# A change to a kernel

A Trainium2 kernel in raw Bass. Each change is traced through the code before it is run; then its result is given, and at the end why.

## The inputs

From the reference program:

~~~python
kernel_name = 'mk_adaln_ffn_d2_seqx_r4_7b3b1c'
~~~

The reference program's inputs, by name, type and shape:

~~~text
x: float32 [2, 1024, 256]
cond_64: float32 [2, 64]
mask_BxS_bf1: bool [2, 1024]
L0_cond_wt: float32 [8, 256]
L0_cond_wg: float32 [8, 64]
L0_cond_w_gate: float32 [8, 256, 128]
L0_cond_w_up: float32 [8, 256, 128]
L0_cond_w_down: float32 [8, 128, 256]
L0_cond_sw_gate: float32 [256, 256]
L0_cond_sw_up: float32 [256, 256]
L0_cond_sw_down: float32 [256, 256]
L0_ffn_router_w: float32 [8, 256]
L0_ffn_expert_gate: float32 [8, 256, 512]
L0_ffn_expert_up: float32 [8, 256, 512]
L0_ffn_expert_down: float32 [8, 512, 256]
L0_ffn_shared_gate: float32 [256, 512]
L0_ffn_shared_up: float32 [256, 512]
L0_ffn_shared_down: float32 [512, 256]
L1_cond_g_norm: float32 [256]
L1_cond_Wq: float32 [256, 1024]
L1_cond_Wkv: float32 [256, 128]
L1_cond_q_scale: float32 [64]
L1_cond_k_scale: float32 [64]
L1_cond_null_attn_bias: float32 [16]
L1_cond_w0: float32 [1, 256]
L1_cond_b0: float32 [256]
L1_cond_g0: float32 [256]
L1_cond_w1: float32 [256, 256]
L1_cond_b1: float32 [256]
L1_cond_g1: float32 [256]
L1_cond_w2: float32 [256, 16]
L1_cond_b2: float32 [16]
L1_cond_Wout: float32 [1024, 256]
L1_cond_g_out: float32 [256]
L1_ffn_Wr: float32 [256, 8]
L1_ffn_W1: float32 [8, 256, 1024]
L1_ffn_W2: float32 [8, 1024, 256]
~~~

## The kernel

This version passes the check below. Parts that the changes do not touch are left out, as marked.

~~~python
import numpy as np
import concourse.bass as bass
from concourse import mybir
from contextlib import ExitStack
F32 = mybir.dt.float32
BF16 = mybir.dt.bfloat16
I32 = mybir.dt.int32
U8 = mybir.dt.uint8
U32 = mybir.dt.uint32
ALU = mybir.AluOpType
ACT = mybir.ActivationFunctionType
AX = mybir.AxisListType.X
P = 128
BATCH, SEQ, D = 2, 1024, 256
TOK = BATCH * SEQ
KT = D // P
NT = TOK // P
BLK = 512
NB = TOK // BLK
TPB = BLK // P
E = 8
HEADS, DH = 16, 64
NCH = HEADS * DH // P
# ... lines 24 to 39 left out
MOE = [dict(mt=1, sh=2, pair=True, top=2), dict(mt=4, sh=4, pair=True, top=1),
# ... lines 41 to 55 left out
def build(nc, A):
    ctx = ExitStack()
    with ctx:
        def sb(name, shape, dt=F32):
            return ctx.enter_context(nc.sbuf_tensor(name, shape, dt))
        def sem(name):
            return ctx.enter_context(nc.semaphore(name))
        xT = sb("xT", [P, KT, TOK])
        cst = sb("cst", [P, C_END])
        par = sb("par", [P, PAR_END])
        wbuf = [sb(f"wbuf{i}", [P, 4096]) for i in range(2)]
        wsh = sb("wsh", [P, 3072])
        small = sb("small", [P, 2048])
        TA = sb("TA", [P, HEADS * SEQ])
        PB = sb("PB", [P, 8192])
        kall = sb("kall", [P, TOK])
# ... lines 72 to 84 left out
        ps = ctx.enter_context(nc.psum_tensor("ps", [P, 8 * BLK], F32))
        def bank(i, n=BLK):
            return ps[:, i * BLK:i * BLK + n]
        ident = cst[:, C_ID:C_ID + P]
        meanm = cst[:, C_MEAN:C_MEAN + P]
        b64 = cst[:, C_B64:C_B64 + P]
        sel2 = cst[:, C_SEL:C_SEL + 2]
        wdesc = cst[:, C_WD:C_WD + E]
        eps = cst[:, C_EPS:C_EPS + 1]
        def pr(name, k=None):
            a, b = PAR[name]
            return par[:, a:b] if k is None else par[:, a + k:a + k + 1]
# ... lines 97 to 112 left out
        qs8, knull, kn1, kn2 = sm(936, 1), sm(937, 2), sm(939, 1), sm(940, 1)
        n2s, rns = sm(944, 72), sm(1016, 72)
# ... lines 115 to 124 left out
        yT = TA[:, 0:KT * TOK].rearrange("p (k t) -> p k t", k=KT)
        aT = TA[:, KT * TOK:2 * KT * TOK].rearrange("p (k t) -> p k t", k=KT)
# ... lines 127 to 134 left out
        ablk = [TA[:, 12288:16384].rearrange("p (c t) -> p c t", c=NCH),
                PB[:, 4096:8192].rearrange("p (c t) -> p c t", c=NCH)]
        xc = PB[:, 0:1024].rearrange("p (k t) -> p k t", k=KT)
        sq = PB[:, 1024:2048].rearrange("p (k t) -> p k t", k=KT)
# ... lines 139 to 149 stand in the diff
        wv = PB[:, 6400:6400 + KT * DH].rearrange("p (k m) -> p k m", k=KT)
        bsel = PB[0:18, 6528:6528 + 9 * P]
        rnT = PB[0:18, 7680:7680 + BLK]
        prob = [PB[:, h * SEQ:(h + 1) * SEQ] for h in range(HG)]
        probT = PB[:, 4096:8192].rearrange("p (k h q) -> p k h q", k=NQ, h=HG)
        wout = wbuf[0][:, 0:NCH * D].rearrange("p (c m) -> p c m", c=NCH)
        rden = [wbuf[1][:, 0:2048].rearrange("p (c t) -> p c t", c=4), wbuf[1][:, 2048:4096].rearrange("p (c t) -> p c t", c=4)]
        dcmp, rcmp, pcmp = wsh[:, 0:256], wsh[:, 256:512], wsh[:, 512:768]
        pnT = wsh[:, 768:1024]
        wnull = wsh[0:HEADS, 1024:1024 + D]
        prT = TA[0:HEADS, 0:TOK]
        l_d = nc.dram_tensor("bias_rows", (HEADS, LROW), F32, kind="Internal").ap()
        q_d = nc.dram_tensor("q_tiles", (P, NCH, TOK), F32, kind="Internal").ap()
        o_d = nc.dram_tensor("attn_num", (P, NCH, TOK), F32, kind="Internal").ap()
        d_d = nc.dram_tensor("attn_den", (HEADS, TOK), F32, kind="Internal").ap()
        xs_d = [nc.dram_tensor(f"slots_in{l}", (SLOTS[l] + (2 * TOK if l == 2 else 0), D), F32, kind="Internal").ap()
                for l in range(3)]
        ys_d = [nc.dram_tensor(f"slots_out{l}", (SLOTS[l], D), F32, kind="Internal").ap() for l in range(3)]
        p_d = nc.dram_tensor("null_prob", (HEADS, TOK), F32, kind="Internal").ap()
        pr_d = nc.dram_tensor("null_share", (HEADS, TOK), F32, kind="Internal").ap()
        r_d = nc.dram_tensor("attn_rden", (HEADS, TOK), F32, kind="Internal").ap()
        const_in = sem("const_in")
        relw_in = sem("relw_in")
        wsh_in = sem("wsh_in")
        ln_src, ln_mean, ln_xc, ln_sq = sem("ln_src"), sem("ln_mean"), sem("ln_xc"), sem("ln_sq")
        ln_var, ln_std, ln_rstd, ln_bc, ln_out = (sem("ln_var"), sem("ln_std"), sem("ln_rstd"), sem("ln_bc"),
                                                  sem("ln_out"))
        silu_done, w1_done, w2_done, rows_done, rows_out = (sem("silu_done"), sem("w1_done"), sem("w2_done"),
                                                            sem("rows_done"), sem("rows_out"))
        logits_done, top_diff, top_exp = sem("logits_done"), sem("top_diff"), sem("top_exp")
        ge_ready, ge_count = sem("ge_ready"), sem("ge_count")
        tie_ready, tie_count = sem("tie_ready"), sem("tie_count")
        rank_ready, rank_count = sem("rank_ready"), sem("rank_count")
        score_done, rows_in, zeroed = sem("score_done"), sem("rows_in"), sem("zeroed")
        M = []
        for l in range(3):
# ... lines 186 to 189 left out
            M.append({n: sem(f"m{l}_{n}") for n in names})
        dchain, cap_chain, att_chain = sem("dve_chain"), sem("cap_chain"), sem("att_chain")
        q_sqfree, q_tr, q_rnT = sem("q_sqfree"), sem("q_tr"), sem("q_rnT")
        pool_init = sem("pool_init")
        qkv_w_in, wout_in = sem("qkv_w_in"), sem("wout_in")
        q_mm, q_copied, q_sq, q_n2, q_std, q_rn, q_rb, q_norm = (
            sem("q_mm"), sem("q_copied"), sem("q_sq"), sem("q_n2"), sem("q_std"), sem("q_rn"), sem("q_rb"),
            sem("q_norm"))
        q_out = [sem("q_out0"), sem("q_out1")]
        v_mm, v_done, lrev_done = sem("v_mm"), sem("v_done"), sem("lrev_done")
        nk_sq, nk_mm, nk_std, nk_done = sem("nk_sq"), sem("nk_mm"), sem("nk_std"), sem("nk_done")
        toep_in = sem("toep_in")
        kv_cur = sem("kv_cur")
        q_in = [sem("q_in0"), sem("q_in1")]
        null_mm, sim_done, added, dn_done = (sem("null_mm"), sem("sim_done"),
                                                        sem("added"), sem("dn_done"))
        exp_done, pn_done, tr_done = sem("exp_done"), sem("pn_done"), sem("tr_done")
        evac = [sem("evac_act"), sem("evac_dve")]
        av_done, o_copied = sem("av_done"), sem("o_copied")
        o_out, batch_stored = [sem("o_out0"), sem("o_out1")], sem("batch_stored")
# ... lines 210 to 216 stand in the diff
        class Blocks:
            def __init__(self, l):
                if l < 2:
                    self.blocks = [dict(nt=SB // P, w=i, row=i * SB, fresh=True) for i in range(2)]
# ... lines 221 to 229 left out
        BL = [Blocks(l) for l in range(3)]
# ... lines 231 to 254 left out
        def _(sp):
            for dst, src in ((cst[:, :], A["cst"]), (par[:, :], A["par"]), (xT[:, :, :], A["xT"]),
                             (wrt, A["wrt"]), (wg[0:64, :], A["wg"]), (cond[0:64, :], A["condT"]),
                             (mask8[:, :], A["mask"]), (bits[:, :], A["bits"])):
                sp.dma_start(dst, src).then_inc(const_in, 16)
            sp.dma_start(rows, A["xrows"]).then_inc(rows_in, 16)
            for dst, src in ((posr, A["posr"]), (w1sb, A["w1"]), (w2sb, A["w2"])):
                sp.dma_start(dst, src).then_inc(relw_in, 16)
# ... lines 263 to 267 left out
            def shared_weights(l):
                sp.dma_start(wsh[:, 0:wcols(MOE[l]["sh"], True)], A[f"wsh{l}"]).then_inc(wsh_in, 16)
            def blocks(l):
                m, bl, src, mt, ss = M[l], BL[l], A[f"wexp{l}"], MOE[l]["mt"], NB * MOE[l]["sh"]
# ... lines 272 to 291 left out
                for i in range(2):
                    sp.sem_inc(m[f"out{i}"], 16)
# ... lines 294 to 339 left out
            for dst, src in ((wqk[:, :, :], A["wqk"]), (wv[:, :, :], A["wv"]), (bsel, A["bsel"])):
                sp.dma_start(dst, src).then_inc(qkv_w_in, 16)
            sp.wait_ge(M[1]["acc"], NB)
            for h in range(HEADS):
                sp.dma_start(TA[:, h * SEQ:(h + 1) * SEQ],
                             bass.AP(l_d.tensor, h * LROW, [[1, P], [1, SEQ]])).then_inc(toep_in, 16)
            for b in range(NB):
                for c in range(NCH):
                    n = b * 9 + c
                    sp.wait_ge(q_norm, n + 1)
                    sp.dma_start(q_d[:, c, b * BLK:(b + 1) * BLK], qout[c % 2]).then_inc(q_out[c % 2], 16)
            for i in range(2):
                sp.wait_ge(q_out[i], 16 * NB * NCH // 2)
            sp.wait_ge(q_norm, NB * 9)
            sp.dma_start(wout, A["wout"]).then_inc(wout_in, 16)
            sp.sem_inc(batch_stored, 1)
            with sp.Fori(0, BATCH) as b:
                def load_q(qt):
                    sp.dma_start(qtile[qt % 2][:, :, :], q_d[:, :, bass.ds(b * SEQ + qt * P, P)])\
# ... lines 359 to 362 left out
                for u in range(UNITS):
# ... lines 364 to 368 left out
                    sp.dma_start(o_d[:, hg * 2:hg * 2 + 2, bass.ds(b * SEQ + qt * P, P)], obuf[u % 2][:, :, :])\
                      .then_inc(o_out[u % 2], 16)
                    sp.dma_start(d_d[hg * HG:(hg + 1) * HG, bass.ds(b * SEQ + qt * P, P)],
                                 dbuf[u % 2][DH:DH + 1, :].rearrange("a (h q) -> a h q", h=HG))\
                      .then_inc(o_out[u % 2], 16)
# ... lines 374 to 379 stand in the diff
                for qt in range(NQ):
                    sp.dma_start(p_d[:, b * SEQ + qt * P:b * SEQ + (qt + 1) * P],
# ... lines 382 to 403 stand in the diff
            sp.dma_start(A["out"], xT[:, :, :]).then_inc(y_out, 16)
            sp.wait_ge(y_out, 16)
# ... lines 406 to 427 stand in the diff
                    for k in range(KT):
                        last = mm(o, src[:, k, t * P:(t + 1) * P], wrt[:, (l * KT + k) * E:(l * KT + k + 1) * E],
                                  start=(k == 0), stop=(k == KT - 1 and l > 0))
                    if l == 0:
                        b = t * P // SEQ
                        last = mm(o, cond[0:64, b:b + 1].broadcast_to((64, P)), wg[0:64, :], start=False, stop=True)
                last.then_inc(logits_done, 1)
            def ranks_pe(l, n):
                for i in range(2):
                    pe.wait_ge(rank_ready, n * 2 + i + 1)
                    mm(bank(7)[:, 0:P], ones_bf[:, :] if i == 0 else tri_bf[:, :], cmpb[:, :], start=True, stop=True)\
                        .then_inc(rank_count, 1)
            def rows_pe(l, src):
                for j in range(NT // 2):
                    if j >= 2:
                        pe.wait_ge(M[l]["rows"], 2 * (j - 1))
                    for t in (2 * j, 2 * j + 1):
                        for k in range(KT):
                            o = (4 + j % 2) * BLK + (t % 2) * D + k * P
                            last = nc.tensor.transpose(ps[:, o:o + P], src[:, k, t * P:(t + 1) * P], ident)
# ... lines 448 to 456 left out
            def shared_pe(l, raw):
                m, sh = M[l], MOE[l]["sh"]
                prev = None
# ... lines 460 to 470 left out
                for n in range(NB):
                    for mi in range(sh):
# ... lines 473 to 475 left out
                        prev = (n, mi, s)
                        s += 1
                down(*prev)
                pe.wait_ge(m["yacc"], NB)
            def blocks_pe(l):
                m, bl, mt, pair = M[l], BL[l], MOE[l]["mt"], MOE[l]["pair"]
                ybank = (4, 5) if l < 2 else (4, 5, 2)
                def turn(it, n0, s0, nblk):
# ... lines 484 to 502 left out
                    s, prev = 0, None
                    for k in range(nblk):
# ... lines 505 to 508 left out
                        for mi in range(mt):
# ... lines 510 to 514 left out
                            prev = (k, mi, s)
# ... lines 516 to 522 left out
            def mix_pe(l):
                m = M[l]
                for b in range(NB):
                    if b >= 2:
                        pe.wait_ge(m["acc"], b - 1)
                    for t in range(TPB):
                        pe.wait_ge(m["mixed"], b * TPB + t + 1)
# ... lines 530 to 535 left out
            for b in range(2):
                ln_pe(LN_REL + 2 * b, lsrc)
                pe.wait_ge(silu_done, 2 * b + 1)
                for mt_ in range(KT):
                    for k in range(KT):
                        last = mm(bank(3 + mt_), w1sb[:, k * D + mt_ * P:k * D + (mt_ + 1) * P], lout[:, k, :],
                                  start=(k == 0), stop=(k == KT - 1))
                last.then_inc(w1_done, 1)
                ln_pe(LN_REL + 2 * b + 1, lsrc)
                pe.wait_ge(silu_done, 2 * b + 2)
                for k in range(KT):
                    last = mm(bank(5)[0:HEADS, :], w2sb[:, k * HEADS:(k + 1) * HEADS], lout[:, k, :],
# ... lines 548 to 550 left out
            mm(bank(6)[:, 0:1], b64, kn1, start=True, stop=True).then_inc(nk_mm, 1)
            pe.wait_ge(nk_std, 1)
            pe.wait_ge(pool_init, 3)
            logits_pe(0, xT)
            ranks_pe(0, 0)
            shared_pe(0, xT)
            blocks_pe(0)
            mix_pe(0)
            pe.wait_ge(M[0]["acc"], NB)
            logits_pe(1, yT)
            rows_pe(1, yT)
            ranks_pe(1, 1)
            shared_pe(1, yT)
            blocks_pe(1)
# ... lines 565 to 579 stand in the diff
                        pe.wait_ge(q_copied, n - 1)
                        pe.wait_ge(q_sq, n - 1)
# ... lines 582 to 611 stand in the diff
                def left(u, banks):
                    last = {}
                    for h in range(HG):
                        for g in range(len(groups(u // NHG))):
# ... lines 616 to 619 left out
                def sims(u):
# ... lines 621 to 624 left out
                    for c in range(2):
                        last = mm(bank(7)[:, 2 * c:2 * c + 2], qtile[qt % 2][:, hg * 2 + c, :], knull,
                                  start=True, stop=True)
                    last.then_inc(null_mm, 1)
                    for h in range(HG):
# ... lines 630 to 634 left out
                        for f in range(0, nk, BLK):
                            w = min(BLK, nk - f)
                            last = mm(ps[:, (h % 2) * 2 * BLK + f:(h % 2) * 2 * BLK + f + w],
# ... lines 638 to 642 left out
                for u in range(UNITS):
# ... lines 644 to 646 left out
                    for h in range(HG):
                        pe.wait_ge(exp_done, (ub + u) * HG + h + 1)
                        for g, (k0, k1) in enumerate(groups(qt)):
# ... lines 650 to 654 left out
                            for kt in range(k0, k1):
                                o = bank(tr_bank(u, h, g))[:, (kt - k0) * P:(kt - k0 + 1) * P]
                                last = nc.tensor.transpose(o, prob[h][:, kt * P:(kt + 1) * P], ident)
# ... lines 658 to 666 left out
                    for kt in range(qt + 1):
                        last = mm(bank(6)[0:DH + 1, :], vcur[:, (NQ - 1 - qt + kt) * (DH + 1):(NQ - qt + kt) * (DH + 1)],
# ... lines 669 to 671 left out
            for b in range(BATCH):
                last = nc.tensor.transpose(bank(0)[:, b * P:(b + 1) * P], pnull[:, b * P:(b + 1) * P], ident)
            last.then_inc(pn_tr, 1)
            pe.wait_ge(wout_in, 16)
            for c in range(NCH):
                last = mm(bank(1)[0:HEADS, 0:D], vsel[:, HEADS - 2 - 2 * c:2 * HEADS - 2 - 2 * c], wout[:, c, :],
                          start=(c == 0), stop=(c == NCH - 1))
            last.then_inc(wn_mm, 1)
            pe.wait_ge(pn_cp, 1)
            pe.wait_ge(wn_cp, 1)
# ... lines 682 to 694 stand in the diff
            with pe.Fori(0, BITS) as i:
                pe.wait_ge(ge_ready, i + 1)
                mm(bank(7)[:, 0:P], ones_bf[:, :], cmpb[:, :], start=True, stop=True).then_inc(ge_count, 1)
            for i in range(3):
                pe.wait_ge(tie_ready, i + 1)
                mm(bank(7)[:, 0:P], ones_bf[:, :] if i < 2 else tri_bf[:, :], cmpb[:, :], start=True, stop=True)\
                    .then_inc(tie_count, 1)
            ranks_pe(2, 2)
            blocks_pe(2)
            mix_pe(2)
# ... lines 705 to 715 stand in the diff
                    act.wait_ge(score_done, 1)
                for t in range(NT):
                    act.wait_ge(m["rowt"], t // 2 + 1)
                    src = ps[:, (4 + t // 2 % 2) * BLK + (t % 2) * D:(4 + t // 2 % 2) * BLK + (t % 2) * D + D]
                    if l == 1:
                        ins = fn(rows[:, t, :], src, ACT.Copy, scale=wts[:, t:t + 1])
                    else:
                        ins = fn(rows[:, t, :], src, ACT.Copy)
                    ins.then_inc(m["rows"], 1)
            def moe_act(l):
                m, bl, mt, sh, pair = M[l], BL[l], MOE[l]["mt"], MOE[l]["sh"], MOE[l]["pair"]
                f = (ACT.Copy, ACT.Silu, ACT.Relu)[l]
                def steps(s0, sizes):
                    for s, n in enumerate(sizes):
                        act.wait_ge(m["gu"], s0 + s + 1)
                        if pair:
                            if s >= 2:
                                act.wait_ge(m["h"], s0 + s - 1)
                            fn(gs[s % 2][:, 0:n], bank(s % 2, n), f).then_inc(m["act"], 1)
                        else:
                            if s >= 2:
                                act.wait_ge(m["down"], s0 + s - 1)
                            fn(hb[s % 2][:, 0:n], bank(s % 2, n), f).then_inc(m["h"], 1)
                sizes = [b["nt"] * P for b in bl.blocks for _ in range(mt)]
                if sh:
                    steps(0, [BLK] * (NB * sh))
                with act.Fori(0, bl.turns) as it:
                    steps(it * len(sizes) + NB * sh, sizes)
                if bl.rest:
                    steps(bl.turns * len(sizes) + NB * sh, sizes[:bl.rest * mt])
            act.wait_ge(const_in, 16 * 8)
            for b in range(2):
                for i in range(2):
                    ln_act(LN_REL + 2 * b + i)
                    act.wait_ge(ln_out, LN_REL + 2 * b + i + 1)
                    fn(lout, lout, ACT.Silu).then_inc(silu_done, 1)
            act.wait_ge(nk_mm, 1)
            fn(kn2, bank(6)[:, 0:1], ACT.Sqrt).then_inc(nk_std, 1)
            def top_act(l):
                act.wait_ge(top_diff, l + 1)
                if l == 0:
                    fn(W2c, Zc, ACT.Exp).then_inc(top_exp, 1)
                elif l == 1:
                    fn(W2c, Zc, ACT.Exp, scale=-1.0).then_inc(top_exp, 1)
                else:
                    fn(R4, R4, ACT.Exp).then_inc(top_exp, 1)
            top_act(0)
            moe_act(0)
# ... lines 764 to 784 stand in the diff
                    qt, hg = divmod(u, NHG)
                    for h in range(HG):
                        act.wait_ge(added, (ub + u) * HG + h + 1)
                        fn(prob[h][:, 0:(qt + 1) * P], prob[h][:, 0:(qt + 1) * P], ACT.Exp,
                           bias=negm[:, (u % 2) * 4 + h:(u % 2) * 4 + h + 1]).then_inc(exp_done, 1)
                    act.wait_ge(dn_done, ub + u + 1)
                    fn(pnull[:, bass.ds(b * (NQ * HEADS) + (qt * HEADS + hg * HG), HG)], dn, ACT.Exp).then_inc(pn_done, 1)
                exps(0)
                for u in range(UNITS):
                    qt, hg = divmod(u, NHG)
                    for h in range(HG):
                        for g, (k0, k1) in enumerate(groups(qt)):
# ... lines 797 to 799 left out
                            fn(probT[:, k0:k1, h, :], bank(tr_bank(u, h, g))[:, 0:(k1 - k0) * P]
                               .rearrange("p (k q) -> p k q", q=P), ACT.Copy).then_inc(evac[0], 1)
# ... lines 802 to 804 left out
            fn(pnT, bank(0)[:, 0:BATCH * P], ACT.Copy).then_inc(pn_cp, 1)
            act.wait_ge(wn_mm, 1)
            fn(wnull, bank(1)[0:HEADS, 0:D], ACT.Copy).then_inc(wn_cp, 1)
# ... lines 808 to 814 stand in the diff
            rows_act(2)
            moe_act(2)
        @block.gpsimd
        def _(pool):
# ... lines 819 to 822 left out
            def put_rows(l):
# ... lines 824 to 828 left out
                for t in range(NT):
                    if l:
                        pool.wait_ge(m["rows"], t + 1)
                    for c in range(MOE[l]["top"]):
                        nc.gpsimd.indirect_dma_start(
                            out=xs_d[l][:, :], out_offset=bass.IndirectOffsetOnAxis(ap=put_i[:, c * NT + t:c * NT + t + 1], axis=0),
                            in_=rows[:, t, :], in_offset=None).then_inc(m["put"], 16)
            def get_rows(l):
# ... lines 837 to 839 left out
                for t in range(NT):
                    if t >= 2:
                        pool.wait_ge(m["mixt"], t - 1)
                    for c in range(MOE[l]["top"]):
                        nc.gpsimd.indirect_dma_start(
                            out=got[t % 2][c], out_offset=None, in_=ys_d[l][:, :],
                            in_offset=bass.IndirectOffsetOnAxis(ap=get_i[:, c * NT + t:c * NT + t + 1], axis=0))\
                            .then_inc(m[f"get{t % 2}"], 16)
            for l in range(2):
                put_rows(l)
                get_rows(l)
            for b in range(NB):
# ... lines 852 to 858 stand in the diff
        def _(dve):
            v = nc.vector
            chain = [0]
            def link(ins):
# ... lines 863 to 879 stand in the diff
                if b:
                    dve.wait_ge(w2_done, b)
                for k in range(KT):
                    last = v.tensor_scalar(lsrc[:, k, :], posr[:, b * BLK:(b + 1) * BLK], pr("w0", k), pr("b0", k),
                                           ALU.mult, ALU.add)
                last.then_inc(ln_src, 1)
                ln_dve(LN_REL + 2 * b, lsrc, lout, "g0")
                dve.wait_ge(w1_done, b + 1)
                for k in range(KT):
                    last = v.tensor_scalar(lsrc[:, k, :], bank(3 + k), pr("b1", k), None, ALU.add)
                last.then_inc(ln_src, 1)
                ln_dve(LN_REL + 2 * b + 1, lsrc, lout, "g1")
# ... lines 892 to 895 left out
            v.tensor_tensor(kn1, pr("nk"), pr("nk"), ALU.mult).then_inc(nk_sq, 1)
            link(v.tensor_scalar(qs8, pr("qs"), 8.0, None, ALU.mult))
# ... lines 898 to 901 left out
            link(v.tensor_tensor(kn2, kn2, pr("nk"), ALU.mult))
            link(v.tensor_tensor(kn2, kn2, pr("ks"), ALU.mult))
            v.tensor_scalar(knull, sel2, kn2, None, ALU.mult).then_inc(nk_done, 1)
            link(v.memset(vsel, 0.0))
            v.tensor_scalar(vsel[:, HEADS - 2:HEADS], sel2, pr("nv"), None, ALU.mult).then_inc(nk_done, 1)
# ... lines 907 to 1056 left out
            def multiply(l, s, s0, n):
# ... lines 1058 to 1066 left out
                v.tensor_tensor(hb[s % 2][:, 0:n], g, bank(2 + s % 2, n), ALU.mult).then_inc(m["h"], 1)
# ... lines 1068 to 1103 left out
            def mix_dve(l, acc):
                m, top = M[l], MOE[l]["top"]
                def add(b):
                    dve.wait_ge(m["mixt"], (b + 1) * TPB)
# ... lines 1108 to 1110 left out
                for t in range(NT):
                    g = got[t % 2]
                    dve.wait_ge(m[f"get{t % 2}"], 16 * top * (t // 2 + 1))
                    if top == 1:
                        dve.sem_inc(m["mixed"], 1)
                    else:
                        link(v.tensor_scalar(g[0], g[0], wts[:, t:t + 1], None, ALU.mult))
                        v.scalar_tensor_tensor(out=g[0], in0=g[1], scalar=wts[:, NT + t:NT + t + 1], in1=g[0],
                                               op0=ALU.mult, op1=ALU.add).then_inc(m["mixed"], 1)
                    if t % TPB == 1 and t > TPB:
                        add(t // TPB - 1)
                add(NB - 1)
                dve.wait_ge(m["acc"], NB)
            route(0)
            shared_dve(0, yT)
            blocks_dve(0)
            mix_dve(0, yT)
            route(1)
# ... lines 1129 to 1139 stand in the diff
                dve.wait_ge(v_mm, b + 1)
                for t in range(TPB):
                    tt = (b ^ 1) * TPB + t
                    o = vall[:, tt * (DH + 1):(tt + 1) * (DH + 1)]
# ... lines 1144 to 1161 stand in the diff
                ub = b * UNITS
                at_c = [0]
                def tick(ins):
                    at_c[0] += 1
                    ins.then_inc(att_chain, 1)
                def adds(u):
# ... lines 1168 to 1173 left out
                    tick(v.tensor_tensor(sn, bank(7)[:, 0:HG], pr("nab")[:, hg * HG:(hg + 1) * HG], ALU.add))
                    for h in range(HG):
# ... lines 1176 to 1182 left out
                        v.tensor_scalar(negm[:, o4 + h:o4 + h + 1], mx[:, o4 + h:o4 + h + 1], sn[:, h:h + 1], -1.0,
                                        ALU.max, ALU.mult).then_inc(added, 1)
# ... lines 1185 to 1188 left out
                v.tensor_copy(kcur[:, :], kall[:, bass.ds(b * SEQ, SEQ)])
                v.tensor_copy(vcur[:, :], vall[:, bass.ds(b * (NQ * (DH + 1)), NQ * (DH + 1))]).then_inc(kv_cur, 1)
                adds(0)
                for u in range(UNITS):
# ... lines 1193 to 1205 left out
                    elif u == 0:
                        dve.wait_ge(batch_stored, b + 1)
                    src = bank(6).rearrange("p (c a q) -> p c a q", c=2, a=2)
                    for a in range(2):
                        v.tensor_copy(obuf[u % 2][a * 64:a * 64 + 64, :, :], src[0:DH, :, a, :])
                    v.tensor_copy(dbuf[u % 2][DH:DH + 1, :], bank(6)[DH:DH + 1, :]).then_inc(o_copied, 1)
                assert at_c[0] == ATT_LINKS
            dve.wait_ge(den_in, 32)
# ... lines 1214 to 1226 stand in the diff
_OUT = ("out_dram", (P, KT, TOK))
def kernel(**inp):
    import numpy as _np
    import concourse.bacc as _bacc
# ... lines 1231 to 1249 left out
    arr["xT"] = c(feat(g["x"].reshape(TOK, D).T))
# ... lines 1251 to 1268 left out
    pieces = dict(w0=col(g["L1_cond_w0"][0]), b0=col(g["L1_cond_b0"]), g0=col(g["L1_cond_g0"]),
                  b1=col(g["L1_cond_b1"]), g1=col(g["L1_cond_g1"]), gn=col(g["L1_cond_g_norm"]),
                  go=col(g["L1_cond_g_out"]), qs=dup(g["L1_cond_q_scale"]), ks=dup(g["L1_cond_k_scale"]),
# ... lines 1272 to 1291 left out
    bsel = _np.zeros((18, 9 * P), _np.float32)
# ... lines 1293 to 1298 left out
    A = {n: nc.dram_tensor(f"{n}_dram", a.shape, _mybir.dt.from_np(a.dtype), kind="ExternalInput").ap()
         for n, a in arr.items()}
    A["out"] = nc.dram_tensor(_OUT[0], _OUT[1], _mybir.dt.float32, kind="ExternalOutput").ap()
# ... lines 1302 to 1305 left out
~~~

## The check

Each version is built for the chip and then run in the instruction-level simulator with its race detector on. The run must end, and the outputs must be finite and agree with the reference within bounds. A version can fail by a data race, a semaphore race, a deadlock, NaN or inf, wrong values, a read of memory that it has not written, or a refusal by the build. The simulator fills memory that was never written with NaN and refuses most reads of bytes that still belong to an earlier tile.

## Change 1, to the kernel above

~~~diff
--- before.py
+++ after.py
@@ -139,11 +139,12 @@
         lsrc = PB[:, 2048:3072].rearrange("p (k t) -> p k t", k=KT)
         lout = PB[:, 3072:4096].rearrange("p (k t) -> p k t", k=KT)
         lrev = lsrc
+        lnb = [lout, wsh[:, 0:1024].rearrange("p (k t) -> p k t", k=KT)]
         posr = PB[:, 4096:5120]
         w1sb = PB[:, 5120:5632]
         w2sb = PB[:, 5632:5664]
         lrow = PB[0:HEADS, 5664:5664 + LROW]
-        qraw = [(wbuf[0][:, c * BLK:(c + 1) * BLK] if c < 8 else wbuf[1][:, 0:BLK]) for c in range(9)]
+        qraw = [wbuf[0][:, c * BLK:(c + 1) * BLK] for c in range(8)] + [wbuf[1][:, c * BLK:(c + 1) * BLK] for c in (0, 5, 6, 7)]
         qsq = [wbuf[1][:, (1 + i) * BLK:(2 + i) * BLK] for i in range(2)]
         qout = [wbuf[1][:, (3 + i) * BLK:(4 + i) * BLK] for i in range(2)]
         wqk = PB[:, 4096:4096 + KT * 9 * P].rearrange("p (k m) -> p k m", k=KT)
@@ -210,7 +211,7 @@
         pn_tr, pn_cp, pn_out, wn_mm, wn_cp, pr_in = (sem("pn_tr"), sem("pn_cp"), sem("pn_out"), sem("wn_mm"), sem("wn_cp"),
                                                  sem("pr_in"))
         den_in, rden_done, rden_out = sem("den_in"), sem("rden_done"), sem("rden_out")
-        ab_in = [sem("ab_in0"), sem("ab_in1")]
+        ab_in, scale_in = [sem("ab_in0"), sem("ab_in1")], sem("scale_in")
         ab_scaled, proj_mm, proj_cp = sem("ab_scaled"), sem("proj_mm"), sem("proj_cp")
         y_out = sem("y_out")
         LN_REL, LN_QKV, LN_PROJ = 0, 4, 8
@@ -374,6 +375,14 @@
                 for i in range(2):
                     sp.wait_ge(o_out[i], (b + 1) * (UNITS * 16))
                 sp.sem_inc(batch_stored, 1)
+            def load_ab(b):
+                sp.dma_start(ablk[b % 2][:, :, :], o_d[:, :, b * BLK:(b + 1) * BLK]).then_inc(ab_in[b % 2], 16)
+            def load_scale(b):
+                for par_ in range(2):
+                    for j in range(2):
+                        sp.dma_start(rden[j][par_ * 64:par_ * 64 + 64, :, :],
+                                     bass.AP(r_d.tensor, (par_ + 8 * j) * TOK + b * BLK,
+                                             [[0, 64], [2 * TOK, 4], [1, BLK]])).then_inc(scale_in, 16)
             sp.dma_start(dcmp, d_d.rearrange("h (a t) -> (h a) t", a=8)).then_inc(den_in, 16)
             sp.wait_ge(pn_cp, 1)
             for b in range(BATCH):
@@ -382,22 +391,20 @@
                                  pnT[qt * HEADS:(qt + 1) * HEADS, b * P:(b + 1) * P]).then_inc(pn_out, 16)
             sp.wait_ge(pn_out, 16 * BATCH * NQ)
             sp.dma_start(pcmp, p_d.rearrange("h (a t) -> (h a) t", a=8)).then_inc(den_in, 16)
+            load_ab(0)
+            load_ab(1)
             sp.wait_ge(rden_done, 1)
             sp.dma_start(r_d.rearrange("h (a t) -> (h a) t", a=8), rcmp).then_inc(rden_out, 16)
             sp.dma_start(pr_d.rearrange("h (a t) -> (h a) t", a=8), pcmp).then_inc(rden_out, 16)
             sp.wait_ge(rden_out, 32)
             sp.dma_start(prT, pr_d).then_inc(pr_in, 16)
-            def load_ab(b):
-                sp.dma_start(ablk[b % 2][:, :, :], o_d[:, :, b * BLK:(b + 1) * BLK]).then_inc(ab_in[b % 2], 16)
-                for par_ in range(2):
-                    for j in range(2):
-                        sp.dma_start(rden[j][par_ * 64:par_ * 64 + 64, :, :],
-                                     bass.AP(r_d.tensor, (par_ + 8 * j) * TOK + b * BLK,
-                                             [[0, 64], [2 * TOK, 4], [1, BLK]])).then_inc(ab_in[b % 2], 16)
-            load_ab(0)
-            for b in range(1, NB):
-                sp.wait_ge(proj_mm, b)
-                load_ab(b)
+            for b in range(NB):
+                if b >= 2:
+                    sp.wait_ge(proj_mm, b - 1)
+                    load_ab(b)
+                if b:
+                    sp.wait_ge(ab_scaled, b)
+                load_scale(b)
             sp.wait_ge(proj_mm, NB)
             blocks(2)
             sp.wait_ge(M[2]["acc"], NB)
@@ -406,22 +413,28 @@
         @block.tensor
         def _(pe):
             mm = nc.tensor.matmul
-            def ln_pe(i, src):
+            def mean_pe(i, src):
                 pe.wait_ge(ln_src, i + 1)
                 for k in range(KT):
                     last = mm(bank(0), meanm, src[:, k, :], start=(k == 0), stop=(k == KT - 1))
                 last.then_inc(ln_mean, 1)
+            def var_pe(i):
                 pe.wait_ge(ln_sq, i + 1)
                 for t in range(TPB):
                     for k in range(KT):
                         last = mm(ps[:, BLK + t:BLK + t + 1], sq[:, k, t * P:(t + 1) * P], meanm[:, 0:1],
                                   start=(k == 0), stop=(k == KT - 1))
                 last.then_inc(ln_var, 1)
+            def spread_pe(i):
                 pe.wait_ge(ln_rstd, i + 1)
                 for t in range(TPB):
                     last = mm(ps[:, 2 * BLK + t * P:2 * BLK + (t + 1) * P],
                               rstd[:, t:t + 1].broadcast_to((P, P)), ident, start=True, stop=True)
                 last.then_inc(ln_bc, 1)
+            def ln_pe(i, src):
+                mean_pe(i, src)
+                var_pe(i)
+                spread_pe(i)
             def logits_pe(l, src):
                 for t in range(NT):
                     o = bank(7)[:, t * E:(t + 1) * E]
@@ -565,15 +578,28 @@
             mix_pe(1)
             pe.wait_ge(M[1]["acc"], NB)
             pe.wait_ge(qkv_w_in, 48)
+            ln_pe(LN_QKV, xT[:, :, 0:BLK])
+            def n2_mm(b, c):
+                pe.wait_ge(q_sq, b * 9 + c + 1)
+                for t in range(TPB):
+                    o = bank(5)[:, (t * 9 + c) * 2:(t * 9 + c) * 2 + 2]
+                    last = mm(o, qsq[c % 2][:, t * P:(t + 1) * P], sel2, start=True, stop=True)
+                last.then_inc(q_n2 if c == 8 else q_sqfree, 1)
+            def spread_norm(b, c):
+                n = b * 9 + c
+                if c == 0:
+                    pe.wait_ge(q_rnT, b + 1)
+                if n >= 2:
+                    pe.wait_ge(q_norm, n - 1)
+                mm(bank(6 + n % 2), bsel[:, c * P:(c + 1) * P], rnT, start=True, stop=True).then_inc(q_rb, 1)
+            def turn_norm(b):
+                pe.wait_ge(q_rn, b + 1)
+                for t in range(TPB):
+                    last = nc.tensor.transpose(bank(0)[0:18, t * P:(t + 1) * P], rns[:, t * 18:(t + 1) * 18], ident)
+                last.then_inc(q_tr, 1)
             for b in range(NB):
-                ln_pe(LN_QKV + b, xT[:, :, b * BLK:(b + 1) * BLK])
                 pe.wait_ge(ln_out, LN_QKV + b + 1)
-                def n2_mm(c):
-                    pe.wait_ge(q_sq, b * 9 + c + 1)
-                    for t in range(TPB):
-                        o = bank(5)[:, (t * 9 + c) * 2:(t * 9 + c) * 2 + 2]
-                        last = mm(o, qsq[c % 2][:, t * P:(t + 1) * P], sel2, start=True, stop=True)
-                    last.then_inc(q_n2 if c == 8 else q_sqfree, 1)
+                nxt = LN_QKV + b + 1
                 for c in range(9):
                     n = b * 9 + c
                     if n >= 2:
@@ -582,30 +608,37 @@
                     if c == 8:
                         pe.wait_ge(lrev_done, b + 1)
                     for k in range(KT):
-                        last = mm(bank(3 + c % 2), wqk[:, k, c * P:(c + 1) * P], (lrev if c == 8 else lout)[:, k, :],
+                        last = mm(bank(3 + n % 2), wqk[:, k, c * P:(c + 1) * P], (lrev if c == 8 else lnb[b % 2])[:, k, :],
                                   start=(k == 0), stop=(k == KT - 1))
                     last.then_inc(q_mm, 1)
+                    if c == 0 and b:
+                        turn_norm(b - 1)
                     if c >= 1:
-                        n2_mm(c - 1)
-                n2_mm(8)
-                if b >= 1:
+                        n2_mm(b, c - 1)
+                        if b:
+                            spread_norm(b - 1, c - 1)
+                    if b + 1 < NB:
+                        if c == 2:
+                            mean_pe(nxt, xT[:, :, (b + 1) * BLK:(b + 2) * BLK])
+                        elif c == 4:
+                            if b:
+                                pe.wait_ge(v_done, b)
+                            var_pe(nxt)
+                        elif c == 6:
+                            spread_pe(nxt)
+                n2_mm(b, 8)
+                if b:
+                    spread_norm(b - 1, 8)
                     pe.wait_ge(v_done, b)
                 for t in range(TPB):
                     for k in range(KT):
                         last = mm(bank(1)[:, t * DH:(t + 1) * DH], lrev[:, k, t * P:(t + 1) * P], wv[:, k, :],
                                   start=(k == 0), stop=(k == KT - 1))
                 last.then_inc(v_mm, 1)
-                pe.wait_ge(q_rn, b + 1)
-                for t in range(TPB):
-                    last = nc.tensor.transpose(bank(5)[0:18, t * P:(t + 1) * P], rns[:, t * 18:(t + 1) * 18], ident)
-                last.then_inc(q_tr, 1)
-                pe.wait_ge(q_rnT, b + 1)
-                for c in range(9):
-                    n = b * 9 + c
-                    if n >= 2:
-                        pe.wait_ge(q_norm, n - 1)
-                    mm(bank(6 + n % 2), bsel[:, c * P:(c + 1) * P], rnT, start=True, stop=True).then_inc(q_rb, 1)
-                pe.wait_ge(v_done, b + 1)
+            turn_norm(NB - 1)
+            for c in range(9):
+                spread_norm(NB - 1, c)
+            pe.wait_ge(v_done, NB)
             pe.wait_ge(nk_done, 2)
             with pe.Fori(0, BATCH) as b:
                 ub = b * UNITS
@@ -682,13 +715,21 @@
             pe.wait_ge(pr_in, 16)
             for b in range(NB):
                 pe.wait_ge(ab_scaled, b + 1)
+                prev = LN_PROJ + b - 1
                 for k in range(KT):
-                    mm(bank(3 + k), wnull[:, k * P:(k + 1) * P], prT[:, b * BLK:(b + 1) * BLK], start=True, stop=False)
+                    o = bank(3 + 2 * (b % 2) + k)
+                    mm(o, wnull[:, k * P:(k + 1) * P], prT[:, b * BLK:(b + 1) * BLK], start=True, stop=False)
                     for c in range(NCH):
-                        last = mm(bank(3 + k), wout[:, c, k * P:(k + 1) * P], ablk[b % 2][:, c, :],
+                        last = mm(o, wout[:, c, k * P:(k + 1) * P], ablk[b % 2][:, c, :],
                                   start=False, stop=(c == NCH - 1))
+                        if b and k == 0 and c == 1:
+                            mean_pe(prev, lsrc)
+                        elif b and k == 0 and c == 5:
+                            var_pe(prev)
+                        elif b and k == 1 and c == 1:
+                            spread_pe(prev)
                 last.then_inc(proj_mm, 1)
-                ln_pe(LN_PROJ + b, lsrc)
+            ln_pe(LN_PROJ + NB - 1, lsrc)
             pe.wait_ge(ln_out, LN_PROJ + NB)
             logits_pe(2, aT)
             rows_pe(2, aT)
@@ -705,11 +746,15 @@
         @block.scalar
         def _(act):
             fn = nc.scalar.activation
-            def ln_act(i):
+            def square_act(i):
                 act.wait_ge(ln_xc, i + 1)
                 fn(sq, xc, ACT.Square).then_inc(ln_sq, 1)
+            def std_act(i):
                 act.wait_ge(ln_var, i + 1)
                 fn(stdc, bank(1)[:, 0:TPB], ACT.Sqrt, bias=eps).then_inc(ln_std, 1)
+            def ln_act(i):
+                square_act(i)
+                std_act(i)
             def rows_act(l):
                 m = M[l]
                 if l == 1:
@@ -764,21 +809,32 @@
             top_act(1)
             rows_act(1)
             moe_act(1)
+            def norm_rows(b):
+                act.wait_ge(q_tr, b + 1)
+                fn(rnT, bank(0)[0:18, :], ACT.Copy).then_inc(q_rnT, 1)
+            ln_act(LN_QKV)
             for b in range(NB):
-                ln_act(LN_QKV + b)
                 for c in range(9):
                     n = b * 9 + c
+                    if n >= len(qraw):
+                        act.wait_ge(q_norm, n - len(qraw) + 1)
                     act.wait_ge(q_mm, n + 1)
-                    if b >= 1:
-                        act.wait_ge(q_norm, n - 9 + 1)
-                    fn(qraw[c], bank(3 + c % 2), ACT.Copy).then_inc(q_copied, 1)
+                    fn(qraw[n % len(qraw)], bank(3 + n % 2), ACT.Copy).then_inc(q_copied, 1)
                     if c >= 2:
                         act.wait_ge(q_sqfree, b * 8 + c - 1)
-                    fn(qsq[c % 2], bank(3 + c % 2), ACT.Square).then_inc(q_sq, 1)
+                    elif b:
+                        act.wait_ge(q_n2, b)
+                    fn(qsq[c % 2], bank(3 + n % 2), ACT.Square).then_inc(q_sq, 1)
+                    if c == 0 and b:
+                        norm_rows(b - 1)
+                    if b + 1 < NB:
+                        if c == 3:
+                            square_act(LN_QKV + b + 1)
+                        elif c == 5:
+                            std_act(LN_QKV + b + 1)
                 act.wait_ge(q_n2, b + 1)
                 fn(n2s, bank(5)[:, 0:72], ACT.Sqrt).then_inc(q_std, 1)
-                act.wait_ge(q_tr, b + 1)
-                fn(rnT, bank(5)[0:18, :], ACT.Copy).then_inc(q_rnT, 1)
+            norm_rows(NB - 1)
             with act.Fori(0, BATCH) as b:
                 ub = b * UNITS
                 def exps(u):
@@ -808,7 +864,7 @@
             for b in range(NB):
                 act.wait_ge(proj_mm, b + 1)
                 for k in range(KT):
-                    last = fn(lsrc[:, k, :], bank(3 + k), ACT.Copy)
+                    last = fn(lsrc[:, k, :], bank(3 + 2 * (b % 2) + k), ACT.Copy)
                 last.then_inc(ln_src, 1)
                 ln_act(LN_PROJ + b)
             top_act(2)
@@ -852,7 +908,7 @@
                 pool.wait_ge(ln_out, LN_QKV + b + 1)
                 if b:
                     pool.wait_ge(v_mm, b)
-                nc.gpsimd.tensor_copy(lrev, lout[:, :, ::-1]).then_inc(lrev_done, 1)
+                nc.gpsimd.tensor_copy(lrev, lnb[b % 2][:, :, ::-1]).then_inc(lrev_done, 1)
             put_rows(2)
             get_rows(2)
         @block.vector
@@ -863,17 +919,25 @@
                 chain[0] += 1
                 ins.then_inc(dchain, 1)
                 dve.wait_ge(dchain, chain[0])
-            def ln_dve(i, src, dst, g):
+            def center_dve(i, src):
+                if i:
+                    dve.wait_ge(ln_out, i)
                 dve.wait_ge(ln_mean, i + 1)
                 v.tensor_tensor(xc, src, bank(0).unsqueeze(1).broadcast_to((P, KT, BLK)), ALU.subtract)\
                     .then_inc(ln_xc, 1)
+            def rstd_dve(i):
                 dve.wait_ge(ln_std, i + 1)
                 v.reciprocal(rstd, stdc).then_inc(ln_rstd, 1)
+            def scale_dve(i, dst, g):
                 dve.wait_ge(ln_bc, i + 1)
                 for k in range(KT):
                     last = v.scalar_tensor_tensor(out=dst[:, k, :], in0=xc[:, k, :], scalar=pr(g, k), in1=bank(2),
                                                   op0=ALU.mult, op1=ALU.mult)
                 last.then_inc(ln_out, 1)
+            def ln_dve(i, src, dst, g):
+                center_dve(i, src)
+                rstd_dve(i)
+                scale_dve(i, dst, g)
             dve.wait_ge(const_in, 16 * 8)
             dve.wait_ge(relw_in, 16 * 3)
             for b in range(2):
@@ -1129,11 +1193,35 @@
             shared_dve(1, xT)
             blocks_dve(1)
             mix_dve(1, xT)
+            for _ in range(NB):
+                dve.sem_inc(ln_src, 1)
+            ln_dve(LN_QKV, xT[:, :, 0:BLK], lnb[0], "gn")
+            def normalise(b, c):
+                n = b * 9 + c
+                dve.wait_ge(q_rb, n + 1)
+                if c < NCH:
+                    dst = qout[c % 2]
+                    w = b * (NCH // 2) + c // 2
+                    if w:
+                        dve.wait_ge(q_out[c % 2], 16 * w)
+                else:
+                    dst = kall[:, (b ^ 1) * BLK:((b ^ 1) + 1) * BLK]
+                v.scalar_tensor_tensor(out=dst, in0=qraw[n % len(qraw)], scalar=(qs8 if c < NCH else pr("ks")),
+                                       in1=bank(6 + n % 2), op0=ALU.mult, op1=ALU.mult).then_inc(q_norm, 1)
             for b in range(NB):
-                if b:
-                    dve.wait_ge(v_mm, b)
-                dve.sem_inc(ln_src, 1)
-                ln_dve(LN_QKV + b, xT[:, :, b * BLK:(b + 1) * BLK], lout, "gn")
+                nxt = LN_QKV + b + 1
+                for c in range(9):
+                    if b:
+                        normalise(b - 1, c)
+                    if b + 1 < NB:
+                        if c == 1:
+                            center_dve(nxt, xT[:, :, (b + 1) * BLK:(b + 2) * BLK])
+                        elif c == 4:
+                            rstd_dve(nxt)
+                        elif c == 6:
+                            if b:
+                                dve.wait_ge(v_mm, b)
+                            scale_dve(nxt, lnb[(b + 1) % 2], "gn")
                 dve.wait_ge(q_std, b + 1)
                 link(v.tensor_scalar(n2s, n2s, 1e-12, None, ALU.max))
                 v.reciprocal(rns, n2s).then_inc(q_rn, 1)
@@ -1144,18 +1232,8 @@
                     v.tensor_scalar(o[:, 0:DH], bank(1)[:, t * DH:(t + 1) * DH], maskf[:, tt:tt + 1], None, ALU.mult)
                     last = v.tensor_copy(o[:, DH:DH + 1], maskf[:, tt:tt + 1])
                 last.then_inc(v_done, 1)
-                for c in range(9):
-                    n = b * 9 + c
-                    dve.wait_ge(q_rb, n + 1)
-                    if c < NCH:
-                        dst = qout[c % 2]
-                        w = b * (NCH // 2) + c // 2
-                        if w:
-                            dve.wait_ge(q_out[c % 2], 16 * w)
-                    else:
-                        dst = kall[:, (b ^ 1) * BLK:((b ^ 1) + 1) * BLK]
-                    v.scalar_tensor_tensor(out=dst, in0=qraw[c], scalar=(qs8 if c < NCH else pr("ks")),
-                                           in1=bank(6 + n % 2), op0=ALU.mult, op1=ALU.mult).then_inc(q_norm, 1)
+            for c in range(9):
+                normalise(NB - 1, c)
             dve.wait_ge(v_done, NB)
             dve.wait_ge(q_norm, NB * 9)
             with dve.Fori(0, BATCH) as b:
@@ -1214,13 +1292,21 @@
             link(v.tensor_tensor(dcmp, dcmp, pcmp, ALU.add))
             link(v.reciprocal(rcmp, dcmp))
             v.tensor_tensor(pcmp, pcmp, rcmp, ALU.mult).then_inc(rden_done, 1)
-            for b in range(NB):
-                dve.wait_ge(ab_in[b % 2], 16 * 5 * (b // 2 + 1))
+            def weigh(b):
+                dve.wait_ge(ab_in[b % 2], 16 * (b // 2 + 1))
+                dve.wait_ge(scale_in, 64 * (b + 1))
                 for j in range(2):
                     a = ablk[b % 2][:, 4 * j:4 * j + 4, :]
                     last = v.tensor_tensor(a, a, rden[j], ALU.mult)
                 last.then_inc(ab_scaled, 1)
-                ln_dve(LN_PROJ + b, lsrc, aT[:, :, b * BLK:(b + 1) * BLK], "go")
+            weigh(0)
+            weigh(1)
+            for b in range(NB):
+                center_dve(LN_PROJ + b, lsrc)
+                rstd_dve(LN_PROJ + b)
+                scale_dve(LN_PROJ + b, aT[:, :, b * BLK:(b + 1) * BLK], "go")
+                if b + 2 < NB:
+                    weigh(b + 2)
             route(2)
             blocks_dve(2)
             mix_dve(2, xT)
~~~

### Trace

1. The diff, in order.
 - `lnb` pairs `lout` (PB 3072:4096) with `wsh[:, 0:1024]`. `qraw` grows from 9 to 12 slots, adding wbuf[1] blocks 5, 6, 7.
 - `scale_in` is a new semaphore; `ab_in` now counts only the `o_d` load.
 - SP: `load_ab(0)` and `load_ab(1)` are issued before `rden_done`; `load_scale` fills `rden` behind `ab_scaled`.
 - PE: `ln_pe` is split into mean (bank 0), var (bank 1) and spread (bank 2). The QKV loop interleaves the next block's layer norm and the previous block's normalisation. The `rns` transpose moves from bank 5 to bank 0, and products use bank `3 + n % 2`.
 - PE projection: banks `3 + 2 * (b % 2) + k`, with layer-norm pieces between its matmuls.
 - ACT, Pool and DVE follow the same reordering; four `ln_src` increments come at once, and `center_dve` waits on `ln_out`.

2. Slots. `qraw` in wbuf[1] covers 0:512 and 2560:4096; `qsq` covers 512:1536 and `qout` 1536:2560. They are disjoint and end at column 4096. `wout` (wbuf[0]) is loaded only after `q_norm` reaches 36. Slot reuse: n=12 waits `q_norm >= 1`, n=13 waits 2, n=35 waits 24; each names the normalise of n-12. Reads of `qraw` follow `q_rb`, which follows `q_sq` of that block's last chunk through PE. No early read exists.

3. Does `lnb[1]` overwrite live data? It is first written after DVE waits for `M[1]["acc"]`, hence after the shared layer consumed its weights. Its later tenants `dcmp`, `rcmp`, `pcmp` and `pnT` come after attention. Rewrites: in block b the DVE does `dve.wait_ge(v_mm, b)` before `scale_dve(nxt, lnb[(b + 1) % 2], ...)`. For b=1 that is lnb[0], read by PE and Pool in block 0. PE's c=8 product waited `lrev_done`, so `v_mm` 1 covers both readers. The suspicion closes there.

4. Bank 0 has two tenants. In block 1, `turn_norm(0)` writes it after PE waited `ln_out` 6, so `center_dve(5)` has read it. ACT copies it to `rnT`, and `spread_norm(0, 0)` at c=1 waits `q_rnT` 1. `mean_pe(6)` comes at c=2, later on PE. After the loop, `spread_norm(3, 0)` waits `q_rnT` 4 before attention can reuse bank 0.

5. Bank 1. In block b, `var_pe(nxt)` waits `v_done` b, so DVE has read block b-1's values. The v matmuls at the block's end follow `spread_pe(nxt)`, which waited `ln_rstd`, hence ACT's Sqrt read is over. In the last block there is no var, but `pe.wait_ge(v_done, b)` remains. Bank 2: spread for nxt follows the block's opening `ln_out` wait, so the earlier scale has read it.

6. Banks 3 and 4. With n parity, n=8 uses 3 and n=9 uses 4; `q_copied` and `q_sq` at n-1 release n-2. Bank 5: could `n2_mm(1, 0)` write while ACT takes its square root? `turn_norm(0)` precedes it on PE and waits `q_rn` 1, which DVE raises after `q_std` 1. That closes it. Banks 6 and 7: n=2 waits `q_norm` 1, and so on.

7. `qsq`, `rnT`, `n2s`. For c >= 2 the wait `b*8+c-1` equals the increment of n2_mm(b, c-2). For c=0, 1 in later blocks, `q_n2 >= b` follows the readers of chunks 7 and 8. `rnT` for b-1 is written after `q_tr` b, whose transposes follow spread_norm(b-2, 8) on PE; the Trainium skill's TensorE page has matmuls complete in program order. `n2s` in block b is rewritten after `q_n2` b+1, behind PE's wait on `q_rn` b.

8. Does the interleaving deadlock? Block 1 by hand.
 - ACT n=9, 10, 11 need no `q_norm`. PE runs n=9, turn_norm(0); ACT's `norm_rows(0)` follows its square of n=9. PE n=10 then n2_mm(1,0), spread_norm(0,0).
 - PE n=11, spread_norm(0,1), mean_pe(6). DVE normalises 0 and 1 and then centers.
 - ACT n=12 needs `q_norm` 1, then `square_act(6)` needs that center. PE c=3 needs only `q_sq` 12 (n=11).
 - PE c=4 needs `q_sq` 13, raised before `square_act`; then var_pe. ACT c=5 needs `q_norm` 3 and `q_mm` 15, then `std_act`. PE c=5 needs `q_sq` 14 from ACT c=4.
 - DVE normalises 2, 3, 4 (`q_rb` 5 from PE c=5), then rstd. PE c=6 spreads normalise 5, then spread_pe. DVE normalises 5 and 6 (`q_rb` 7 at PE c=7), then scale.
 - PE c=8 waits `lrev_done` 2: Pool needs `ln_out` 6 and `v_mm` 1, both available. ACT n=17 needs `q_norm` 6. spread_norm(0,8) needs `q_norm` 7.

 Block 0 lacks the normalise terms. Block 2 shifts every count by 9, and n=18 to 20 need `q_norm` 7 to 9, already reached. The last block has no next layer norm, and its normalise pairs with the tail loops. No cycle.

9. `qout` and the layer-norm scratch. The `q_out` wait still has `w = b*4 + c//2`, matching SP's stores. `xc` is guarded by `ln_out` i. `sq` is rewritten only after `ln_xc`, past the previous var. `ln_src` is 4 after the first phase, 8 after the four increments, and PE's waits 5 to 8 are met after `acc`; ACT raises 9 for `LN_PROJ`, matching `i + 1` with i = 8. Since all of `xT` is finished, raising all four early exposes nothing.

10. Early `load_ab(1)` into PB 4096:8192, the `probT` area. SP has passed both `o_out` totals, which follow every `o_copied`, hence every AV matmul. `load_ab(0)` into TA 12288:16384 likewise follows all bias adds. `o_d` stores have completed. `lsrc`, `xc` and `sq` sit below PB column 4096, and `prT` ends at TA column 2048, `aT` at 8192.

11. Projection counts. `load_scale` issues 2 × 2 DMAs, 64 in all; `weigh(b)` waits `64 * (b + 1)`. Block b+1's loads begin only after `ab_scaled` b+1, so no later DMA can fill a partial count. `ab_in` gets 16 per slot turn; load_ab(2) waits `proj_mm` 1 and load_ab(3) waits 2, the matching readers. `rden` is overwritten after `ab_scaled`; its increment is on the second multiply, and the skill calls the VectorE queue strict FIFO.

12. Projection cycle. weigh(0), weigh(1) release PE blocks 0 and 1. PE block 1 then serves mean, var and spread of LN 8; DVE scales and runs weigh(2), whose loads need `proj_mm` 1 and `ab_scaled` 2. PE block 2 follows. Block 3 needs weigh(3), after LN 9, served within block 2. The last `ln_pe` is outside. Banks 3/4 return at b=2 after `mean_pe(8)` waited `ln_src` 9, raised after ACT's copies. Open accumulations in banks 3 to 6 are untouched by starts in banks 0, 1, 2: the skill's PSUM page limits a clear to one bank. `lsrc` is rewritten after ACT passed `ln_xc` and `ln_var` of the former block, so both its readers finished.

13. Legality. Pool reads `lnb` in SBUF; each VectorE normalise has one PSUM tensor; ACT writes `rnT` in SBUF.

14. No fault survives. The riskiest new access is bank 0 shared by the transposes and the means, closed by `pe.wait_ge(q_rnT, b + 1)` before c=2. Lines left out could hide another tenant of `wsh`, but its weight loads and later tenants make that unlikely. A pass is forecast.

Verdict before the run: it passes the check (chance of passing: 88 in 100).

### Result

The version passed the check.

## Why change 1 passed

A near version failed with a data race:

~~~text
RaceCondition: Single-core race (core 0)
WRITE(PB) without proper synchronization with prior op READ(PB) which is DVE instruction #1804, but this WRITE is only synchronized with DVE instructions through #1803.
Prior Instruction I-10273 : DVE TensorScalarPtr wait:S[ln_bc]>=11 out=[dt.float32@TA_set+5120:[[16384, 128], [1, 512]]] in=[dt.float32@PB_set:[[8192, 128], [1, 512]], dt.float32@par_set+12:[[35, 128], [1, 1]], dt.float32@ps_set+1024:[[4096, 128], [1, 512]]] op0=AluOpType.mult reverse0=False op1=AluOpType.mult reverse1=False apply_transpose=False is_tensor_scalar_addr=False is_scalar_tensor_tensor=True is_tensor_tensor_scan=False negate_second_output=False 
[cut]
~~~

From that version to this one:

~~~diff
--- before.py
+++ after.py
@@ -921,4 +921,6 @@
                 dve.wait_ge(dchain, chain[0])
             def center_dve(i, src):
+                if i:
+                    dve.wait_ge(ln_out, i)
                 dve.wait_ge(ln_mean, i + 1)
                 v.tensor_tensor(xc, src, bank(0).unsqueeze(1).broadcast_to((P, KT, BLK)), ALU.subtract)\
~~~

The weakest place is `xc` in the projection phase: `center_dve` overwrites what the previous `scale_dve` read. The line that keeps it right is `dve.wait_ge(ln_out, i)`, which the near version lacks.

The message's reader has `ln_bc` >= 11, so it is layer norm 10. Its output offset 5120 is 4096 + 2 × 512, the b=2, k=0 part of `aT`, and it reads PB from 0, which is `xc`. The message does not print the write; it is likely `center_dve` of layer norm 11.

That write waits for `ln_mean` 12. PE reaches this mean after `spread_pe(prev)` for layer norm 10, which waited `ln_rstd` 11. This proves the reciprocal complete, likely #1803, but not the scale #1804 behind it.

The old kernel got the order from weighing block b+1 after scaling block b, through `ab_scaled`, `proj_mm` and `ln_src`. Here weighing runs two ahead. Layer norms 9 and 10 remain covered by `weigh(2)` and `weigh(3)`, but `if b + 2 < NB` leaves no weigh after b=2. In QKV, PE's opening `ln_out` wait covers it.

The deciding rule comes from the message together with the repair: the message names an earlier DVE read that no wait orders before the overwrite, and the repair puts the missing semaphore wait in front of a DVE overwrite.

On a chip. No chip run of this version is shown, and a pass in the simulator leaves that open.

The trace in hindsight. The forecast was right. Step 9 decided it: "`xc` is guarded by `ln_out` i" is the line the near version lacks, though the step does not show why layer norm 11 needs it. Step 14 ranked bank 0 as riskiest instead; the near run points to `xc`.

Step 8 has two slips. "PE c=3 needs only `q_sq` 12": `spread_norm(0, 2)` also waits `q_norm` 1, which DVE has already raised. "Block 2 shifts every count by 9": `ln_out`, `v_mm`, `v_done` and `q_rnT` waits rise by 1. Neither opens a cycle.

Steps 3 and 10 rested partly on left-out lines, namely other users of `wsh` and the bias adds; the pass settles both for the simulator.

To carry over. When work is moved ahead in a software-pipelined kernel, check whether the moved instruction's semaphore also ordered reuse of a scratch buffer on the same engine, and trace the last trips, where the prefetched work stops.
